# A change to a kernel

A Trainium2 kernel in raw Bass. Each change is traced through the code before it is run; then its result is given, and at the end why.

## The inputs

From the reference program:

~~~python
kernel_name = 'mk_lm_tower_d2_tok_ids512_r4_522131'
~~~

The reference program's inputs, by name, type and shape:

~~~text
x: int32 [64, 256]
L0_tok_weight: float32 [8000, 128]
L0_attn_Wqkv: float32 [384, 128]
L0_attn_temperature: float32 [8, 1, 1]
L0_attn_Wproj: float32 [128, 128]
L0_attn_bproj: float32 [128]
L0_ffn_W_router: float32 [128, 32]
L0_ffn_b_router: float32 [32]
L0_ffn_W_up: float32 [8, 128, 341]
L0_ffn_b_up: float32 [8, 341]
L0_ffn_W_down: float32 [32, 341, 128]
L0_ffn_b_down: float32 [32, 128]
L1_attn_Wq: float32 [128, 1024]
L1_attn_Wk: float32 [128, 1024]
L1_attn_Wv: float32 [128, 1024]
L1_attn_Wo: float32 [1024, 128]
L1_attn_bo: float32 [128]
L1_ffn_gate_w: float32 [128, 8]
L1_ffn_gate_b: float32 [8]
L1_ffn_w1: float32 [8, 128, 256]
L1_ffn_b1: float32 [8, 256]
L1_ffn_w2: float32 [8, 256, 128]
L1_ffn_b2: float32 [8, 128]
~~~

## The kernel

This version passes the check below. Parts that the changes do not touch are left out, as marked.

~~~python
from contextlib import ExitStack
import concourse.bass as bass
from concourse import mybir
F32 = mybir.dt.float32
F16 = mybir.dt.float16
F32R = mybir.dt.float32r
BF16 = mybir.dt.bfloat16
U32 = mybir.dt.uint32
U16 = mybir.dt.uint16
I32 = mybir.dt.int32
ALU = mybir.AluOpType
ACT = mybir.ActivationFunctionType
AX = mybir.AxisListType
P = 128
C = 128
NTOK = 64 * 256
# ... lines 17 to 26 left out
H1 = 8
E1, F1 = 8, 256
BIG = 1e30
UT = P
PORTS = ((0, 13), (13, 21), (21, 26), (26, 32))
NK = len(PORTS)
XR, WR, YR = 11, 6, 4
REGS = [(g1 - g0) * TG * P + UT for g0, g1 in PORTS]
AREAS = [E1 * (r + UT) for r in REGS]
BASES = [sum(AREAS[:k]) for k in range(NK)]
# ... lines 37 to 42 stand in the diff
    return [k for k, (g0, g1) in enumerate(PORTS) if g0 <= g < g1][0]
# ... lines 44 to 51 stand in the diff
            steps.append(unit)
    return steps, at
def first(i):
    return isinstance(i, int) and i == 0
class Steps:
    def __init__(self, eng, sem, base=0):
        self.eng, self.sem, self.base, self.n = eng, sem, base, 0
    def done(self, ins):
        ins.then_inc(self.sem, 1)
        self.n += 1
    def wait(self):
        self.eng.wait_ge(self.sem, self.base + self.n)
def lm_tower(nc, x, L0_tok_weight, L0_attn_Wqkv, L0_attn_temperature, L0_attn_Wproj, L0_attn_bproj,
# ... lines 65 to 67 left out
    with ExitStack() as ctx:
        def sb(name, shape, dt=F32):
            return ctx.enter_context(nc.sbuf_tensor(name, shape, dt))
        def sem(name):
            return ctx.enter_context(nc.semaphore(name))
# ... lines 73 to 79 left out
        spread_rows = nc.dram_tensor("spread_rows", (sum(AREAS), XW), F32).ap()
        bundle = nc.dram_tensor("bundle", (E1, P, WB), F32).ap()
# ... lines 82 to 86 left out
        ident = sb("ident", [P, P])
# ... lines 88 to 106 left out
        ids = sb("ids", [P, NT], U32)
        vo_place = sb("vo_place", [P, 4, 2 * TG * C])
        pr_place = sb("pr_place", [P, 3, 2 * TG * C])
        def group_view(place, k):
            return place[:, k].rearrange("p (q j c) -> p q j c", q=2, j=TG)
        idst = sb("idst", [P, 4, TG], U32)
        xg = vo_place[:, 0:2].rearrange("p k (q j c) -> p (k q) j c", q=2, j=TG)
# ... lines 114 to 119 left out
        xn = group_view(vo_place, 2)
        xT = vo_place[:, 3].rearrange("p (q t) -> p q t", q=2)
        kk = group_view(pr_place, 0)
# ... lines 123 to 126 left out
        oo = group_view(pr_place, 1)
        oT = pr_place[:, 2].rearrange("p (q t) -> p q t", q=2)
# ... lines 129 to 138 left out
        before = sb("before", [P, P])
# ... lines 140 to 142 left out
        half16 = vo_place[:, 0:2].rearrange("p k n -> p (k n)").bitcast(U16)
        thr = sb("thr", [P, 1])
        thrh = sb("thrh", [P, 1])
        thrw = sb("thrw", [P, 2], U32)
# ... lines 147 to 167 left out
        idx = sb("idx", [P, 4, TG], U32)
# ... lines 169 to 193 left out
        vo = vo_place[:].rearrange("p (q j) n -> p q j n", q=2)
# ... lines 195 to 197 left out
        pr_flat = pr_place[:].rearrange("p k n -> p (k n)")
# ... lines 199 to 204 left out
        b1n = sb("b1n", [E1, F1])
# ... lines 206 to 209 left out
        xr4s = [kb[:, o:o + 8 * XW].rearrange("p (k j c) -> p k j c", k=2, j=TG) for o in (0, 1552)]
# ... lines 211 to 216 left out
        topi = sb("topi", [P, TG, 8], U32)
# ... lines 218 to 222 left out
        row0 = sb("row0", [P, NK, E1], I32)
        desti = sb("desti", [P, 2, TG], I32)
        dest = sb("dest", [P, 2, TG])
        nextrow = sb("nextrow", [P, NK, E1])
# ... lines 227 to 229 left out
        pos = sb("pos", [P, 2, TG], U32)
        padrow = sb("padrow", [P, XW])
        ends = sb("ends", [1, NK, E1], U32)
        ui = sb("ui", [P, NK], I32)
        uf = sb("uf", [P, NK])
        row0f = sb("row0f", [P, NK, E1])
        nun = sb("nun", [P, E1])
        nuni = sb("nuni", [P, E1], U32)
        cun = sb("cun", [P, E1])
        past = sb("past", [P, E1])
        ux = sb("ux", [P, 1])
        ur = sb("ur", [P, 1])
        unit_x = sb("unit_x", [P, NK], U32)
        unit_r = sb("unit_r", [P, NK], U32)
        pcf = pc[:].rearrange("p e t -> p (e t)")
        b2s = pcf[:, 3072:4096].rearrange("p (x c) -> p x c", x=E1)
# ... lines 246 to 254 stand in the diff
        with ExitStack() as early:
            def sbe(name, shape):
                return early.enter_context(nc.sbuf_tensor(name, shape, F32))
            wqn = sbe("wqn", [P, H1 * C])
            wkn = sbe("wkn", [P, H1 * C])
            wvn = sbe("wvn", [P, H1 * C])
            won = sbe("won", [P, H1, C])
        wqk_part = [sb(f"wqk_part{k}", [P, H1, C], F32R) for k in range(2)]
        wvo_part = [sb(f"wvo_part{k}", [P, H1, C], F32R) for k in range(2)]
# ... lines 264 to 355 left out
        head_mm = sem("head_mm")
        h3_ready = sem("h3_ready")
        h3_out = [sem(f"h3_out{p}") for p in range(2)]
        NB = NTOK // (2 * P)
        GBANK, VBANK, SBANK, TBANK, OBANK = 0, 2, (3, 4), 5, 1
        S_LAG, N_LAG, T_LAG, O_LAG = 1, 2, 3, 4
        def there(u, count=NB * H1):
# ... lines 363 to 372 left out
        lg4_ready = sem("lg4_ready")
        gap_ready = sem("gap_ready")
        gap_exp = sem("gap_exp")
        mask_ready = sem("mask_ready")
        rank_mm = sem("rank_mm")
        rank_read = sem("rank_read")
        twice = sem("twice")
        pos_ready = sem("pos_ready")
        spread = sem("spread")
        padded = sem("padded")
# ... lines 383 to 388 stand in the diff
        yw_ready = sem("yw_ready")
        upu_mm = sem("upu_mm")
        hTu_ready = sem("hTu_ready")
        yu_ready = sem("yu_ready")
        z_out = [sem(f"z_out{q}") for q in range(YR)]
        z_in = [sem(f"z_in{p}") for p in range(2)]
        res_step = sem("res_step")
        res_ready = sem("res_ready")
        out_done = [sem(f"out_done{p}") for p in range(2)]
        NU = E0 // 4
        NP = NG // 2
        STEPS, STEP_AT = place_steps()
        INSIDE = len(STEP_AT)
# ... lines 402 to 407 stand in the diff
            return bank[7] if c < INSIDE else bank[(7, 5)[(c - INSIDE) % 2]]
        def free_at(c):
            return c if c <= INSIDE else c - 1
        def given(t, q):
            return 16 * len([v for v in range(t) if v % YR == q])
        HALF = NG * P // 2
        HIGH = 14
# ... lines 415 to 421 stand in the diff
        def rounds(eng, one):
            for w in range(2):
                one(0, w)
            for v in range(1, NP // 2 - 1):
                for w in range(2):
                    one(v, w)
            for w in range(2):
                one(NP // 2 - 1, w)
        def within(i):
            return not isinstance(i, int) or 0 <= i < NP
        block = ctx.enter_context(nc.Block())
        @block.sync
        def _(sp):
# ... lines 435 to 450 left out
            def store_rows(g, p):
                sp.wait_ge(p_ready, g + 1)
                sp.dma_start(xrow_g[bass.ds(g, 1)].rearrange("a p j c -> (a p) j c"), xr[:, p]).then_inc(stored_x[p], 16)
            def one(v, w):
# ... lines 455 to 458 left out
                for p in range(2):
                    g = 2 * i + p
                    sp.wait_ge(h1_ready, g + 1)
                    sp.dma_start(hbuf_g[bass.ds(g, 1)].rearrange("a p j c -> (a p) j c"), h1[:, p]).then_inc(stored[p], 16)
# ... lines 463 to 468 left out
            def load_up(u, p):
                sp.dma_start(wup[:, p], L0_ffn_W_up[bass.ds(u, 1)].rearrange("a h f -> (a h) f")).then_inc(wup_in[p], 16)
            def load_down(e, p):
                w = L0_ffn_W_down[bass.ds(e, 1)].rearrange("a f h -> (a f) h")
                sp.dma_start(wdn[:, p, 0:2], w[0:2 * P].rearrange("(k p) h -> p k h", p=P)).then_inc(wdn_in[p], 16)
                sp.dma_start(wdn[0:FCH[2], p, 2], w[2 * P:FF]).then_inc(wdn_in[p], 16)
                sp.dma_start(wdn[FCH[2]:FCH[2] + 1, p, 2], L0_ffn_b_down[bass.ds(e, 1)]).then_inc(wdn_in[p], 16)
# ... lines 476 to 487 left out
            def load_h2(n, p):
                sp.dma_start(hx[:, p], hbuf_b[bass.ds(n, 1)].rearrange("a p j c -> (a p) j c")).then_inc(h2_in[p], 16)
# ... lines 490 to 496 left out
            sp.wait_ge(consts4, 10 + 3 * NK)
            for k in range(NK):
                sp.dma_start(spread_rows[BASES[k] + E1 * REGS[k]:BASES[k] + AREAS[k]].rearrange("(j p) c -> p j c", p=P),
                             padrow[:].unsqueeze(1).to_broadcast([P, E1, XW])).then_inc(w_d2, 16)
            def make_bundle():
                sp.wait_ge(w_d2, 16 * (3 + NK))
                sp.wait_ge(b1_ready, 1)
                place = bundle.rearrange("x p c -> p x c")
                sp.dma_start(place[:, :, 0:F1], w1s).then_inc(bundled, 16)
                sp.dma_start(place[:, :, F1:F1 + 2 * C], w2s).then_inc(bundled, 16)
                sp.dma_start(place[:, :, F1 + 2 * C:F1 + 2 * C + 2], b1T[:]).then_inc(bundled, 16)
                sp.dma_start(place[:, :, F1 + 2 * C + 2:WB], b2s).then_inc(bundled, 16)
            def pad_regions(k):
                g1 = PORTS[k][1]
                sp.wait_ge(table_step, PER_TABLE * k + 1)
                for e in range(E1):
                    end = sp.value_load(ends[0:1, k, e:e + 1], min_val=0, max_val=BASES[k] + E1 * REGS[k] - UT)
                    sp.dma_start(spread_rows[bass.ds(end, UT)], padrow[:]).then_inc(padded, 16)
                sp.wait_ge(bundled, 64)
                sp.wait_ge(padded, 16 * E1 * (k + 1))
# ... lines 517 to 532 stand in the diff
                    sp.dma_start(out_g[bass.ds(c - 2, 1)].rearrange("a p j c -> (a p) j c"), res[:, c % 2]).then_inc(out_done[c % 2], 16)
                if c < NG:
                    k = portion(c)
                    if c == PORTS[k][0]:
                        for q in range(YR):
                            sp.wait_ge(z_out[q], given(UNIT0[k + 1], q))
                        for q in range(2):
                            sp.wait_ge(h3_out[q], 16 * PORTS[k][1])
                    sp.dma_start(zx[:, c % 2], zbuf_g[bass.ds(c, 1)].rearrange("a p j c -> (a p) j c")).then_inc(z_in[c % 2], 16)
                    sp.dma_start(h3x[:, c % 2], h3buf_g[bass.ds(c, 1)].rearrange("a p j c -> (a p) j c")).then_inc(z_in[c % 2], 16)
            def store_h(n):
                sp.wait_ge(h3_ready, n + 1)
                sp.dma_start(h3buf_b[bass.ds(n, 1)].rearrange("a p j c -> (a p) j c"), h3[:, n % 2]).then_inc(h3_out[n % 2], 16)
            for u in range(NB * H1):
                n, h = u // H1, u % H1
                i, p = n // 2, n % 2
                if h == 1 and n + 2 < NB:
# ... lines 550 to 554 left out
                if u == 2 * H1:
                    make_bundle()
                for k in range(NK):
                    if (i, p, h) == (PORTS[k][1] + 1, 1, 4):
                        pad_regions(k)
                if u + 2 in STEP_AT and STEPS[STEP_AT[u + 2]][0] is not None:
                    load_unit(STEPS[STEP_AT[u + 2]][0])
                if u in RESULT_AT:
                    turn_result(RESULT_AT[u])
            store_h(NB - 1)
# ... lines 565 to 572 stand in the diff
                    turn_result(late + 2)
            for c in range(PORTS[NK - 1][0], NG + 2):
                turn_result(c)
            for p in range(2):
                sp.wait_ge(out_done[p], 16 * (NG // 2))
        @block.gpsimd
        def _(pool):
            pool.memset(ident[:], 0.0).then_inc(consts, 1)
            pool.memset(ones[:], 1.0).then_inc(consts, 1)
            pool.memset(head[:], 1.0).then_inc(consts, 1)
            pool.memset(vv[:, :, :, C:C + 1], 1.0).then_inc(consts, 1)
            pool.wait_ge(consts, 4)
            pool.affine_select(out=ident[:], in_=ident[:], compare_op=ALU.not_equal, fill=1.0, base=0,
# ... lines 586 to 611 left out
            pool.memset(padrow[:, C + 1:XW].bitcast(U32), NOWHERE).then_inc(consts4, 1)
            for k in range(NK):
                pool.iota(row0[:, k], pattern=[[REGS[k], E1]], base=BASES[k], channel_multiplier=0).then_inc(consts4, 1)
                pool.iota(ui[:, k:k + 1], pattern=[[0, 1]], base=BASES[k], channel_multiplier=UT).then_inc(consts4, 1)
            pool.wait_ge(consts4, 4 + 2 * NK)
            pool.tensor_copy(which[:], whichi[:]).then_inc(consts4, 1)
            for k in range(NK):
# ... lines 619 to 625 left out
            pool.tensor_copy(identb[:], ident[:]).then_inc(consts4, 1)
            pool.wait_ge(consts4, 12 + 3 * NK)
# ... lines 628 to 630 left out
            def gather(g, w, p):
                q = 2 * w + p
                pool.tensor_copy(idst[:, q], ids[:, bass.ds(TG * g, TG)]).then_inc(idst_ready, 1)
                pool.wait_ge(idst_ready, g + 1)
                pool.nop(nofuse=True)
                for j in range(TG):
                    pool.indirect_dma_start(out=xg[:, q, j], out_offset=None, in_=L0_tok_weight,
                                            in_offset=bass.IndirectOffsetOnAxis(ap=idst[:, q, j:j + 1], axis=0))\
# ... lines 639 to 645 left out
            def keep_probs(g, p):
                pool.wait_ge(p_ready, g + 1)
                pool.nop(nofuse=True)
                pool.tensor_copy(pa[:, bass.ds(g * TG, TG)], pg[:, p]).then_inc(pa_ready, 1)
# ... lines 650 to 670 left out
            def take(e, q):
# ... lines 672 to 674 left out
                for c in range(TG):
                    pool.indirect_dma_start(out=xe[:, p, c], out_offset=None, in_=xrow,
                                            in_offset=bass.IndirectOffsetOnAxis(ap=idx[:, q, c:c + 1], axis=0))\
                        .then_inc(xe_in[p], 16)
            def give(e, p, q):
                pool.wait_ge(ye_ready, e + 1)
                pool.nop(nofuse=True)
                for c in range(TG):
                    pool.indirect_dma_start(out=hbuf, out_offset=bass.IndirectOffsetOnAxis(ap=idx[:, q, c:c + 1], axis=0),
                                            in_=ye[:, p, c], in_offset=None, compute_op=ALU.add).then_inc(added[p], 16)
# ... lines 685 to 710 left out
            def scatter(g, k, j):
# ... lines 712 to 715 left out
                pool.indirect_dma_start(out=spread_rows, out_offset=bass.IndirectOffsetOnAxis(ap=pos[:, k, j:j + 1], axis=0),
                                        in_=xr4s[g % 2][:, k, j], in_offset=None).then_inc(spread, 16)
            def residual(n):
                i, p = n // 2, n % 2
                pool.wait_ge(h2_in[p], 16 * (i + 1))
                if n >= 2:
                    pool.wait_ge(h3_ready, n - 1)
                pool.tensor_tensor(hb[:, p], hx[:, p], bo[:].unsqueeze(1).to_broadcast([P, 2, C]), ALU.add)\
                    .then_inc(hb_ready, 1)
            def give_unit(t):
# ... lines 726 to 732 stand in the diff
                if c >= 2:
                    pool.wait_ge(out_done[c % 2], 16 * (c // 2))
                pool.tensor_tensor(res[:, c % 2], zx[:, c % 2, :, 0:C], zx[:, c % 2, :, C:2 * C], ALU.add).then_inc(res_step, 1)
            def add_residual(c):
                pool.wait_ge(res_step, c + 1)
                pool.tensor_tensor(res[:, c % 2], res[:, c % 2], h3x[:, c % 2], ALU.add).then_inc(res_ready, 1)
            for u in range(NB * H1):
                n, h = u // H1, u % H1
                i, p = n // 2, n % 2
# ... lines 742 to 746 left out
                if u - 2 in STEP_AT and STEPS[STEP_AT[u - 2]][2] is not None:
                    give_unit(STEPS[STEP_AT[u - 2]][2])
# ... lines 749 to 761 left out
            for t in range(UNIT0[NK - 1], UNIT0[NK]):
                give_unit(t)
            for q in range(YR):
                pool.wait_ge(z_out[q], given(UNIT0[NK], q))
        @block.scalar
        def _(act):
            act.wait_ge(consts, 7)
            act.wait_ge(prep_t, 5)
            act.activation(ids[:], bank[0][:, 0:P], ACT.Copy).then_inc(ids_ready, 1)
            act.activation(wqkvT[:], bank[1][:, 0:3 * C], ACT.Copy).then_inc(prep_c, 1)
            act.activation(wprojT[:], bank[2][:, 0:C], ACT.Copy).then_inc(prep_c, 1)
            act.wait_ge(prep_t, 7)
            act.activation(headc[:], bank[3][:, 0:H0], ACT.Copy).then_inc(prep_c, 1)
            act.activation(mtemp[:], bank[4][:, 0:P], ACT.Copy).then_inc(prep_c, 1)
            def normalise(dst, src, a):
                for j in range(TG):
                    ins = act.activation(dst[:, j, 0:C], src[:, j], ACT.Identity, bias=nm[:, a, j:j + 1], scale=rs[:, a, j:j + 1])
# ... lines 779 to 787 left out
            def second_turned(g, p):
                act.wait_ge(x2T_mm, g + 1)
                act.activation(x2T[:, p], bank[4 * p + 3][:, :], ACT.Copy).then_inc(x2T_ready, 1)
# ... lines 791 to 793 left out
            def probs_turned(g, p):
                act.wait_ge(pT_mm, g + 1)
                act.activation(kb[:, bass.ds(g * P, P)], bank[4 * p + 3][:, 0:P], ACT.Copy).then_inc(pT_ready, 1)
            def one(v, w):
                i = 2 * v + w
                g0, r0 = 2 * i, 2 * (i - 1)
                for p in range(2):
                    act.wait_ge(xT_mm, g0 + p + 1)
                    act.activation(xT[:, p], bank[4 * p][:, :], ACT.Copy).then_inc(xT_ready, 1)
                for p in range(2):
                    for m in range(2):
                        b2 = bank[4 * p + 1 + m][:, :].rearrange("p (j n) -> p j n", j=2)
                        act.wait_ge(kv_mm, 2 * (g0 + p) + m + 1)
                        act.activation(kk[:, p, 2 * m:2 * m + 2], b2[:, :, 0:C], ACT.Relu).then_inc(kv_ready, 1)
                        act.activation(vv[:, p, 2 * m:2 * m + 2, 0:C], b2[:, :, C:2 * C], ACT.Copy).then_inc(kv_ready, 1)
# ... lines 809 to 811 left out
                for p in range(2):
                    act.wait_ge(q_mm, g0 + p + 1)
                    act.activation(qT[:, p], bank[4 * p][:, :], ACT.Relu).then_inc(q_ready, 1)
# ... lines 815 to 823 left out
                for p in range(2):
                    act.wait_ge(oT_mm, g0 + p + 1)
                    act.activation(oT[:, p], bank[4 * p + 1][:, :], ACT.Copy).then_inc(oT_ready, 1)
# ... lines 827 to 841 left out
            for k in range(0, 8, 2):
                act.wait_ge(pcT_mm, k + 1)
                act.activation(pc[:, 4 * k:4 * k + 4], bank[k][:, :].rearrange("p (e t) -> p e t", e=4), ACT.Copy).then_inc(pc_ready, 1)
            act.wait_ge(bup_mm, 1)
            act.activation(bupT[:, 0:2], bank[1][:, 0:16].rearrange("p (k u) -> p k u", k=2), ACT.Copy).then_inc(bup_ready, 1)
            act.activation(bupT[0:FCH[2], 2], bank[1][0:FCH[2], 16:24], ACT.Copy).then_inc(bup_ready, 1)
            words = kb[:].bitcast(U16)
            act.wait_ge(pT_ready, NG)
            act.activation(half16[:, HALF:2 * HALF], words[:, 2 * HALF + 1::2], ACT.Copy).then_inc(cnt_act_ready, 1)
            act.wait_ge(cnt_act_ready, 1)
            for b in range(COUNTS - 1):
                act.wait_ge(cand_ready, b + 1)
                act.activation(junk[:, HALF:2 * HALF], half16[:, HALF:2 * HALF], ACT.Sign, bias=candc[:, 0:1], scale=-1.0,
                               accum_out=cnta[:, 0:1]).then_inc(cnt_act_ready, 1)
                h, part = b // 3, b % 3
                if h < H1 and part == 1:
                    act.wait_ge(wT_mm, h + 1)
                    act.activation(wT[:], bank[2][:, 0:3 * C].rearrange("p (k c) -> p k c", k=3), ACT.Copy).then_inc(wT_ready, 1)
                if 1 <= h <= H1 and part == 0:
                    act.wait_ge(fold_mm, h)
                    act.activation(wqk[:, h - 1], bank[3][:, 0:C], ACT.Copy, scale=float(C) ** -0.5).then_inc(fold_ready, 1)
                    act.activation(wvo[:, h - 1], bank[3][:, C:2 * C], ACT.Copy).then_inc(fold_ready, 1)
                if b == 3 * H1 + 1:
                    act.wait_ge(b1_mm, 1)
                    act.activation(b1T[:].rearrange("p x k -> p k x"), bank[2][:, 0:2 * E1].rearrange("p (k x) -> p k x", k=2), ACT.Copy).then_inc(b1_ready, 1)
            act.wait_ge(bup_ready, 2)
            act.wait_ge(consts2, 10)
            def rows_turned(e):
                act.wait_ge(xeT_mm, e + 1)
                act.activation(xeT[:], bank[0][:, :], ACT.Copy).then_inc(xeT_ready, 1)
            def hidden(v, last):
                if not first(v):
                    act.wait_ge(ac_ready, 12 * v)
                act.activation(bupg[:, 0:2], bupT[:, 0:2, bass.ds(v, 1)].rearrange("p k a -> p (k a)"), ACT.Copy).then_inc(bup_ready, 1)
                act.activation(bupg[0:FCH[2], 2:3], bupT[0:FCH[2], 2, bass.ds(v, 1)], ACT.Copy).then_inc(bup_ready, 1)
                act.wait_ge(bup_ready, 4 + 2 * v)
                for q in range(4):
                    e = 4 * v + q
                    for k in range(3):
                        act.wait_ge(up_mm, 3 * e + k + 1)
                        act.activation(ac[0:FCH[k], k], bank[1 + k][0:FCH[k], :], ACT.Silu, bias=bupg[0:FCH[k], k:k + 1])\
# ... lines 883 to 890 left out
            def turned(n, p):
                act.wait_ge(xT3_mm, n + 1)
                act.activation(xT3[:, p], bank[VBANK][:, 0:2 * P], ACT.Copy)
                act.activation(x_part[0][:, p], bank[VBANK][:, 0:2 * P], ACT.Copy).then_inc(xT3_ready, 1)
            def exps(u, h):
# ... lines 896 to 899 left out
                act.activation(pr[:, h % 4, 0:P], s2[:, 0:P], ACT.Exp, bias=nmax[:, h % 4, 0:1],
                               accum_out=rsum[:, h % 4, 0:1])
                act.activation(pr[:, h % 4, P:3 * P], s2[:, P:3 * P], ACT.Exp, bias=nmax[:, h % 4, 1:2],
                               accum_out=rsum[:, h % 4, 1:2]).then_inc(exp_ready, 1)
            act.wait_ge(fold_ready, 2 * H1)
            act.activation(wqk_part[0][:], wqk[:], ACT.Copy).then_inc(part_ready, 1)
            act.activation(wvo_part[0][:], wvo[:], ACT.Copy).then_inc(part_ready, 1)
            turned(0, 0)
            def gates_turned(g):
                act.wait_ge(xT4_mm, g + 1)
                act.activation(xT4, bank[GBANK][:, :], ACT.Copy).then_inc(xT4_ready, 1)
            def gaps(g):
                act.wait_ge(gap_ready, g + 1)
                act.activation(tw[:, 1], gap[:], ACT.Exp).then_inc(gap_exp, 1)
            def unit_step(c):
                x, up, down = STEPS[c]
                act.wait_ge(xy_mm, c + 1)
                if x is not None:
                    act.activation(xTu[:, x % 2], xy_bank(c)[:, 0:P], ACT.Copy).then_inc(xTu_ready, 1)
# ... lines 919 to 931 stand in the diff
                    n = 2 * i + p
                    for h in range(H1):
                        u = H1 * n + h
                        if u - 1 in STEP_AT:
                            unit_step(STEP_AT[u - 1])
                        if (p, h) == (1, 1) and there(i - 1):
                            gates_turned(i - 1)
                        if h % 2 == 0:
                            act.wait_ge(g_mm, 4 * n + h // 2 + 1)
                            act.activation(gT[:, h // 2 % 2], bank[GBANK][:, :], ACT.Copy).then_inc(g_ready, 1)
                        if h < 4:
                            act.wait_ge(vo_mm, 4 * n + h + 1)
                            act.activation(vo[:, p, h % 2, (h // 2) * 512:(h // 2 + 1) * 512], bank[VBANK][:, :], ACT.Copy)\
                                .then_inc(vo_ready, 1)
                        if h == 5 and not (last and p == 1):
                            turned(n + 1, 1 - p)
                        if there(u - S_LAG):
                            exps(u - S_LAG, (h - S_LAG) % H1)
                        if (p, h) == (1, 5) and there(i - 1):
                            gaps(i - 1)
            heads(0, False)
            for i in range(1, NB // 2 - 1):
                heads(i, False)
            heads(NB // 2 - 1, True)
# ... lines 956 to 962 stand in the diff
            dve.wait_ge(w_in, 16 * 7)
            dve.tensor_copy(idrowf[:], idrow[:]).then_inc(prep_c, 1)
            dve.wait_ge(consts, 7)
            dve.tensor_scalar(headt[:], head[:], temp[:, 0:1], None, ALU.mult).then_inc(prep_c, 1)
            def stats(src, a, steps):
                for j in range(TG):
                    steps.done(dve.bn_stats(st[:, a, j], src[:, j]))
                steps.wait()
                dve.nop(nofuse=True)
                for j in range(TG):
# ... lines 973 to 975 left out
            def inv_sqrt(k, steps, v, y, t, h):
# ... lines 977 to 980 left out
                elif k == 1:
                    ins = dve.tensor_scalar(t.bitcast(U32), h.bitcast(U32), 1, None, ALU.logical_shift_right)
                elif k == 2:
                    ins = dve.tensor_scalar(y.bitcast(I32), t.bitcast(I32), -1.0, float(0x5F3759DF), ALU.mult, ALU.add)
                elif k == 3:
                    ins = dve.tensor_scalar(h, h, -0.5, None, ALU.mult)
                elif k % 3 == 1:
                    ins = dve.tensor_tensor(t, y, y, ALU.mult)
                elif k % 3 == 2:
                    ins = dve.tensor_tensor(t, t, h, ALU.mult)
                else:
                    ins = dve.scalar_tensor_tensor(out=y, in0=t, scalar=1.5, in1=y, op0=ALU.add, op1=ALU.mult)
                steps.done(ins)
            def roots(a, b, steps, used):
                if used:
                    dve.wait_ge(xn_ready, used[0])
                    if used[1] is not None:
# ... lines 998 to 1001 left out
                dve.scalar_tensor_tensor(out=nm[:, a:b], in0=mv[:, a:b, :, 0], scalar=-1.0, in1=rs[:, a:b],
                                         op0=ALU.mult, op1=ALU.mult).then_inc(root_ready, 1)
# ... lines 1004 to 1018 left out
            def router_probs(g, p, steps):
# ... lines 1020 to 1027 left out
                dve.tensor_tensor(pg[:, p], lg[:, p], sm[:, p].unsqueeze(2).to_broadcast([P, TG, E0]), ALU.mult)
                dve.tensor_tensor(xr[:, p, :, C:ROW], lg[:, p], sm[:, p].unsqueeze(2).to_broadcast([P, TG, E0]), ALU.mult)\
# ... lines 1030 to 1034 left out
            def one(v, w):
# ... lines 1036 to 1047 left out
                for p in range(2):
                    s4 = bank[4 * p + 1][:, 0:2 * (C + 1)].rearrange("p (b n) -> p b n", b=2)
                    dve.wait_ge(kvs_mm, g0 + p + 1)
                    dve.tensor_tensor(md[:, p, :, 0:C], s4[:, :, 0:C], mtemp[:].unsqueeze(1).to_broadcast([P, 2, C]), ALU.mult)
                    dve.tensor_tensor(md[:, p, :, C:C + H0], headc[:].unsqueeze(1).to_broadcast([P, 2, H0]),
                                      s4[:, :, C:C + 1].to_broadcast([P, 2, H0]), ALU.mult).then_inc(md_ready, 1)
                for p in range(2):
# ... lines 1055 to 1063 left out
                    for m in range(2):
                        for j in range(2):
                            o5 = ob[m][:, j * (C + H0):j * (C + H0) + C].rearrange("p (h d) -> p h d", h=H0)
                            last = dve.tensor_tensor(oo[:, p, 2 * m + j].rearrange("p (h d) -> p h d", h=H0), o5,
                                                     den[:, p, 2 * m + j].unsqueeze(2).to_broadcast([P, H0, D0]), ALU.mult)
# ... lines 1069 to 1104 left out
            dve.tensor_scalar(lanesh[:], lanes[:], -0.5, None, ALU.mult)
# ... lines 1106 to 1112 left out
            def settle(b, bit):
# ... lines 1114 to 1117 left out
                find.done(dve.tensor_scalar(keep[:], bank[0][:, 0:1], need[:, 0:1], bit, ALU.is_ge, ALU.mult))
# ... lines 1119 to 1132 left out
            find.done(dve.tensor_scalar(need[:], bank[0][:, 0:1], -1.0, float(CAP - 4 * HALF), ALU.mult, ALU.add))
            dve.wait_ge(cnt_act_ready, HIGH + 2)
            find.wait()
            find.done(dve.scalar_tensor_tensor(out=half16, in0=half16, scalar=thrh[:, 0:1], in1=words[:, 0::2],
                                               op0=ALU.is_equal, op1=ALU.mult))
# ... lines 1138 to 1150 left out
            find.done(dve.tensor_scalar(quota[:], bank[0][:, 0:1], -1.0, float(CAP), ALU.mult, ALU.add))
            find.wait()
            dve.tensor_scalar(diag[:, 0], ident[0:E0, 0:E0], thrw[0:E0, 0:1].bitcast(F32), None, ALU.mult)
            dve.tensor_scalar(diag[:, 1], ident[0:E0, 0:E0], quota[0:E0, 0:1], None, ALU.mult).then_inc(diag_ready, 1)
# ... lines 1155 to 1159 left out
            def rank(e, n):
                v = pc[:, bass.ds(e, 1)].rearrange("p a t -> p (a t)")
                n.done(dve.tensor_scalar(sel[:, 0], v, tq[:, 0, bass.ds(e, 1)], None, ALU.is_gt))
                n.done(dve.tensor_scalar(sel[:, 1], v, tq[:, 0, bass.ds(e, 1)], None, ALU.is_equal))
                n.wait()
                dve.tensor_tensor_scan(cum[:, 0], ones[:], sel[:, 0], 0.0, ALU.mult, ALU.add)
                dve.tensor_tensor_scan(cum[:, 1], ones[:], sel[:, 1], 0.0, ALU.mult, ALU.add).then_inc(cum_ready, 1)
            def place(e, n):
# ... lines 1168 to 1170 left out
                q = tq[:, 1, bass.ds(e, 1)]
# ... lines 1172 to 1180 left out
                dve.scalar_tensor_tensor(out=oneh[:], in0=slot16[:], scalar=edge[:, 1:2], in1=from0[:],
                                         op0=ALU.is_lt, op1=ALU.mult).then_inc(oneh_ready, 1)
            def number(e, q, n, guard):
# ... lines 1184 to 1194 left out
                if guard is not None:
                    dve.wait_ge(added[q % 2], guard)
                dve.tensor_copy(idx[:, q], cnt4[:]).then_inc(idx_ready, 1)
            def gates(e, p, n, guard):
# ... lines 1199 to 1201 left out
                n.done(dve.tensor_copy(gate[:, p], xe[:, p, :, bass.ds(C + e, 1)].rearrange("p c a -> p (c a)")))
                n.wait()
            def weigh(e, p):
                dve.wait_ge(dn_mm, e + 1)
                dve.tensor_tensor(ye[:, p], bank[4][:, :].rearrange("p (c h) -> p c h", c=TG),
                                  gate[:, p].unsqueeze(2).to_broadcast([P, TG, C]), ALU.mult).then_inc(ye_ready, 1)
# ... lines 1208 to 1251 left out
            def prep_norm(n, p):
# ... lines 1253 to 1255 left out
                for j in range(2):
                    ins = dve.tensor_scalar(xn3[:, j], hx[:, p, j], mv3[:, j, 0:1], r3[:, 0, j:j + 1], ALU.subtract, ALU.mult)
# ... lines 1258 to 1266 left out
            def norm_first(u, h):
                dve.wait_ge(rinv_ready, u + 1)
                dve.tensor_scalar(pr[:, h % 4, 0:P], pr[:, h % 4, 0:P], rinv[:, h % 4, 0:1], None, ALU.mult)
            def norm_rest(u, h):
                dve.tensor_scalar(pr[:, h % 4, P:3 * P], pr[:, h % 4, P:3 * P], rinv[:, h % 4, 1:2], None, ALU.mult)\
                    .then_inc(pr_ready, 1)
            def turn(u, h):
                dve.wait_ge(prT_mm, u + 1)
                if not isinstance(u, int) or u >= 2:
                    dve.wait_ge(head_mm, u - 1)
                dve.tensor_copy(prT[:, h % 2], bank[TBANK][:, 0:3 * P]).then_inc(prT_ready, 1)
            gate_steps = {"per": 0}
            dve.wait_ge(consts4, 10 + 3 * NK)
# ... lines 1280 to 1295 left out
            def gate_norm(g):
# ... lines 1297 to 1300 left out
                for j in range(TG):
                    ins = dve.tensor_scalar(xr4s[g % 2][:, 0, j, 0:C], hh[:, j], mv4[:, j, 0:1], r4[:, 0, j:j + 1], ALU.subtract, ALU.mult)
# ... lines 1303 to 1331 left out
            def gate_weights(g):
# ... lines 1333 to 1336 left out
                n_.done(dve.tensor_copy(xr4[:, :, :, C + 1:XW].bitcast(U32).rearrange("p k j a -> p k (j a)"), dest[:]))
# ... lines 1338 to 1341 left out
                n_.done(dve.tensor_tensor(tw[:, 1], tw[:, 1], tw[:, 0], ALU.mult))
                n_.wait()
                n_.done(dve.tensor_copy(xr4[:, :, :, C:C + 1].rearrange("p k j a -> p k (j a)"), tw[:]))
            def gate_place(g):
# ... lines 1346 to 1351 left out
                for k in range(2):
                    ins = dve.tensor_tensor(posm[:, k], hit[:, k], rk[:], ALU.mult)
# ... lines 1354 to 1373 left out
            def finish(n, q, i, p):
                dve.wait_ge(head_mm, H1 * n + H1)
# ... lines 1376 to 1381 left out
            def table(k, r):
# ... lines 1383 to 1388 left out
                elif r == 1:
                    n_.done(dve.tensor_scalar(nuni[:], nun[:], float(UT - 1), None, ALU.add))
# ... lines 1391 to 1394 left out
                elif r == 4:
                    n_.done(dve.tensor_tensor_scan(cun[:], ones[:, 0:E1], nun[:], 0.0, ALU.mult, ALU.add))
                    n_.done(dve.tensor_scalar(nun[:], nun[:], -float(UT), float(REGS[k]), ALU.mult, ALU.add))
                elif r == 5:
                    n_.done(dve.tensor_scalar(past[:], cun[:], slotc[:, 0:1], None, ALU.is_le, ALU.add, accum_out=ux[:, 0:1]))
                    n_.wait()
                    n_.done(dve.tensor_tensor(past[:], past[:], nun[:], ALU.mult))
                else:
                    n_.done(dve.tensor_scalar(unit_x[:, k:k + 1], ux[:], float(E1 - 1), None, ALU.min))
                    n_.done(dve.tensor_reduce(ur[:], past[:], AX.X, ALU.add))
                    n_.wait()
                    dve.tensor_tensor(unit_r[:, k:k + 1], uf[:, k:k + 1], ur[:], ALU.add).then_inc(table_ready, 1)
                    assert n_.n == PER_TABLE
            def unit_out(c):
                down = STEPS[c][2]
                if down is None:
                    return
                dve.wait_ge(yw_ready, down + 1)
# ... lines 1413 to 1420 stand in the diff
                    n = 2 * i + p
                    for h in range(H1):
                        u = H1 * n + h
                        if h in (1, 2, 3) and not (last and p == 1):
                            root = [prep_root, 5 * (h - 1)]
                        elif p == 0 and h in (5, 6, 7) and there(i - 1):
                            root = [gate_root, 5 * (h - 5)]
                        else:
                            root = [None, 0]
                        def root_step(root=root):
# ... lines 1431 to 1464 left out
                        for k in range(NK):
# ... lines 1466 to 1472 left out
            for i in range(2, NB // 2 - 1):
                slots(i, False)
            slots(NB // 2 - 1, True)
            U = NB * H1
# ... lines 1477 to 1486 left out
            finish(NB - 1, 1, NB // 2, 0)
# ... lines 1488 to 1496 left out
            for r in range(TABLE_PARTS):
                table(NK - 1, r)
# ... lines 1499 to 1507 left out
            for c in range(INSIDE, len(STEPS)):
                unit_out(c)
                for r in range(3):
                    if c - INSIDE == (4, 27, 38)[r] and late + r < PORTS[NK - 1][0]:
                        results(late + r)
            for c in range(PORTS[NK - 1][0], NG):
                results(c)
        @block.tensor
        def _(pe):
# ... lines 1517 to 1519 left out
            pe.transpose(bank[0][:, 0:P], idrowf[:], ident[:]).then_inc(prep_t, 1)
            for k in range(3):
                pe.transpose(bank[1][:, k * P:(k + 1) * P], wqkv_n[:, k], ident[:]).then_inc(prep_t, 1)
            pe.transpose(bank[2][:, 0:P], wproj_n[:], ident[:]).then_inc(prep_t, 1)
            pe.transpose(bank[3][:, 0:H0], head[:], ident[0:H0, 0:H0]).then_inc(prep_t, 1)
            pe.matmul(bank[4][:, 0:P], headt[:], head[:], start=True, stop=True).then_inc(prep_t, 1)
            pe.wait_ge(prep_c, 6)
            def second_turn(g, p):
# ... lines 1528 to 1530 left out
                for j in range(TG):
                    ins = pe.transpose(bank[4 * p + 3][:, j * P:(j + 1) * P], xr[:, p, j, 0:C], ident[:])
# ... lines 1533 to 1539 left out
            def turn_probs(g, p):
                pe.wait_ge(p_ready, g + 1)
                pe.transpose(bank[4 * p + 3][:, 0:P], pg[:, p].rearrange("p j e -> p (j e)"), ident[:]).then_inc(pT_mm, 1)
            def one(v, w):
                i = 2 * v + w
                g0, r0 = 2 * i, 2 * (i - 1)
                for p in range(2):
                    pe.wait_ge(xn_ready, g0 + p + 1)
                    for j in range(TG):
                        ins = pe.transpose(bank[4 * p][:, j * P:(j + 1) * P], xn[:, p, j], ident[:])
# ... lines 1550 to 1584 left out
                for p in range(2):
                    pe.wait_ge(o_ready, g0 + p + 1)
                    for j in range(TG):
                        ins = pe.transpose(bank[4 * p + 1][:, j * P:(j + 1) * P], oo[:, p, j], ident[:])
# ... lines 1589 to 1606 left out
            for k in range(8):
                for j in range(4):
                    ins = pe.transpose(bank[k][:, j * P:(j + 1) * P], pa[:, :, 4 * k + j], ident[:])
# ... lines 1610 to 1612 left out
            for k in range(3):
                ins = pe.transpose(bank[1][0:FCH[k], 8 * k:8 * k + 8], bup_n[:, k * P:k * P + FCH[k]], ident[0:8, 0:8])
# ... lines 1615 to 1626 left out
            for b in range(COUNTS):
                count(b)
                h, part = b // 3, b % 3
                if h < H1 and part == 0:
                    if h > 0:
                        pe.wait_ge(wT_ready, h)
                    for k, w in enumerate((wqn, wkn, wvn)):
                        ins = pe.transpose(bank[2][:, k * C:(k + 1) * C], w[:, h * C:(h + 1) * C], ident[:])
# ... lines 1635 to 1641 left out
                if b == 3 * H1:
                    pe.wait_ge(wT_ready, H1)
                    for k in range(2):
                        ins = pe.transpose(bank[2][:, k * E1:(k + 1) * E1], b1n[:, k * P:(k + 1) * P], ident[0:E1, 0:E1])
# ... lines 1646 to 1664 left out
            def turn_rows(e, p, guard):
                pe.wait_ge(xe_in[p], guard)
                for c in range(TG):
                    ins = pe.transpose(bank[0][:, c * P:(c + 1) * P], xe[:, p, c, 0:C], ident[:])
# ... lines 1669 to 1699 left out
            pe.wait_ge(consts4, 13 + 3 * NK)
# ... lines 1701 to 1703 left out
            def turned(n):
# ... lines 1705 to 1707 left out
                for j in range(2):
                    ins = pe.transpose(bank[VBANK][:, j * P:(j + 1) * P], xn3[:, j], ident[:])
# ... lines 1710 to 1721 left out
            def turns(u, h):
# ... lines 1723 to 1725 left out
                for k in range(3):
                    ins = pe.transpose(bank[TBANK][:, k * P:(k + 1) * P], pr[:, h % 4, k * P:(k + 1) * P], ident[:])
                ins.then_inc(prT_mm, 1)
            def sums(u, h, p, n):
# ... lines 1730 to 1734 left out
                        pe.wait_ge(h3_ready, n)
                v0, v1 = (vo[:, p, j, h * C:(h + 1) * C] for j in range(2))
                pe.matmul(o[:, 0:P], prT[:, h % 2, 0:P], v0, start=(h == 0), stop=False, skip_group_check=True)
                pe.matmul(o[:, P:2 * P], prT[:, h % 2, P:2 * P], v0, start=False, stop=False, skip_group_check=True)
                pe.matmul(o[:, P:2 * P], prT[:, h % 2, 2 * P:3 * P], v1, start=False, stop=(h == H1 - 1),
                          skip_group_check=True).then_inc(head_mm, 1)
            def unit_step(c):
                x, up, down = STEPS[c]
                if upto(free_at(c), 0):
                    pe.wait_ge(xTu_ready, upto(free_at(c), 0))
# ... lines 1745 to 1756 stand in the diff
                    pe.wait_ge(xTu_ready, up + 1)
# ... lines 1758 to 1764 stand in the diff
                for p in range(2):
                    n = 2 * i + p
                    for h in range(H1):
                        u = H1 * n + h
                        if h == 0:
                            pe.wait_ge(parts_split, n + 3)
                        if (p, h) == (1, 1) and there(i - 1):
                            pe.wait_ge(g_ready, 4 * n + 1)
                            gate_turn(i - 1)
# ... lines 1774 to 1809 left out
            def gate_turn(g):
                pe.wait_ge(xn4_ready, g + 1)
                for j in range(TG):
                    ins = pe.transpose(bank[GBANK][:, j * P:(j + 1) * P], xr4s[g % 2][:, 0, j, 0:C], ident[:])
# ... lines 1814 to 1831 left out
            for i in range(2, NB // 2 - 1):
                slots(i, False)
            slots(NB // 2 - 1, True)
            U = NB * H1
            scores(U - 1, H1 - 1, 1, NB - 1)
            turns(U - 3, H1 - 3)
            sums(U - 4, H1 - 4, 1, NB - 1)
            turns(U - 2, H1 - 2)
            sums(U - 3, H1 - 3, 1, NB - 1)
            turns(U - 1, H1 - 1)
            sums(U - 2, H1 - 2, 1, NB - 1)
            sums(U - 1, H1 - 1, 1, NB - 1)
# ... lines 1844 to 1849 left out
            pe.wait_ge(h3_ready, NB)
            for c in range(INSIDE, len(STEPS)):
# ... lines 1852 to 1871 left out
~~~

## The check

Each version is built for the chip and then run in the instruction-level simulator with its race detector on. The run must end, and the outputs must be finite and agree with the reference within bounds. A version can fail by a data race, a semaphore race, a deadlock, NaN or inf, wrong values, a read of memory that it has not written, or a refusal by the build. The simulator fills memory that was never written with NaN and refuses most reads of bytes that still belong to an earlier tile.

## Change 1, to the kernel above

~~~diff
--- before.py
+++ after.py
@@ -37,6 +37,8 @@
 NUNS = [2 * TG * (g1 - g0) + E1 for g0, g1 in PORTS]
 UNIT0 = [sum(NUNS[:k]) for k in range(NK + 1)]
 WB = F1 + 2 * C + 2 + C
+LAGS = (0, 1, 3)
+END0, ER = UNIT0[NK - 1], 12
 XW = C + 2
 NOWHERE = 1 << 20
 def portion(g):
@@ -44,8 +46,8 @@
 def place_steps():
     steps, at = [], {}
     for k, (g0, g1) in enumerate(PORTS):
-        for r in range(NUNS[k] + 2):
-            unit = [UNIT0[k] + r - d if 0 <= r - d < NUNS[k] else None for d in range(3)]
+        for r in range(NUNS[k] + LAGS[2]):
+            unit = [UNIT0[k] + r - d if 0 <= r - d < NUNS[k] else None for d in LAGS]
             slot = (g1 + 2) * 2 * H1 + r
             if slot < NTOK // (2 * P) * H1:
                 at[slot] = len(steps)
@@ -246,9 +248,19 @@
         xu = kb[:, 2592:2592 + XR * XW].rearrange("p (u c) -> p u c", u=XR)
         wu = pa[:].rearrange("p j e -> p (j e)")[:, 0:WR * WB].rearrange("p (u c) -> p u c", u=WR)
         xTu = pcf[:, 0:256].rearrange("p (u t) -> p u t", u=2)
-        hTu = pcf[:, 256:768].rearrange("p (u k t) -> p u k t", u=2, k=2)
-        yw = pcf[:, 768:1024].rearrange("p (u c) -> p u c", u=2)
-        yu = pcf[:, 1024:1536].rearrange("p (u c) -> p u c", u=YR)
+        hTu = pcf[:, 256:1024].rearrange("p (u k t) -> p u k t", u=3, k=2)
+        yw = pcf[:, 1024:1280].rearrange("p (u c) -> p u c", u=2)
+        yu = pcf[:, 1280:1792].rearrange("p (u c) -> p u c", u=YR)
+        vof = vo_place[:].rearrange("p k n -> p (k n)")
+        xu_end = pr_place[:].rearrange("p k n -> p (k n)")[:, 0:ER * XW].rearrange("p (u c) -> p u c", u=ER)
+        wu_end = vof[:, 0:6 * WB].rearrange("p (u c) -> p u c", u=6)
+        def xu_at(t):
+            return xu[:, t % XR] if t < END0 else xu_end[:, (t - END0) % ER]
+        def wu_at(t):
+            if t < END0:
+                return wu[:, t % WR]
+            q = (t - END0) % ER
+            return wu[:, q] if q < WR else wu_end[:, q - WR]
         zx = junk[:].bitcast(F32).rearrange("p (q j c) -> p q j c", q=2, j=TG)
         h3x = pcf[:, 2048:3072].rearrange("p (q j c) -> p q j c", q=2, j=TG)
         res = pcf[:, 3072:4096].rearrange("p (q j c) -> p q j c", q=2, j=TG)
@@ -383,6 +395,10 @@
         table_step = sem("table_step")
         table_ready = sem("table_ready")
         xu_in = [sem(f"xu_in{q}") for q in range(WR)]
+        end_in = xu_in + [sem(f"end_in{q}") for q in range(WR, ER)]
+        def end_there(j):
+            q = j % ER
+            return 32 * (j // ER + 1 + (len(range(q, END0, WR)) if q < WR else 0))
         xy_mm = sem("xy_mm")
         xTu_ready = sem("xTu_ready")
         bundled = sem("bundled")
@@ -402,6 +418,8 @@
         PER_TABLE = 11
         def upto(c, d):
             return sum(st[d] is not None for st in STEPS[:max(c, 0)])
+        def portion_of(t):
+            return [k for k in range(NK) if UNIT0[k] <= t < UNIT0[k + 1]][0]
         def xy_bank(c):
             return bank[6] if c < INSIDE else bank[(6, 1)[(c - INSIDE) % 2]]
         def up_bank(c):
@@ -415,7 +433,7 @@
         COUNTS = HIGH + 1 + 16 + 1
         RESULT_AT = {}
         for k, (g0, g1) in enumerate(PORTS):
-            ended = (g1 + 2) * 2 * H1 + NUNS[k] + 2 + 6
+            ended = (g1 + 2) * 2 * H1 + NUNS[k] + LAGS[2] + 6
             for g in range(g0, g1):
                 if ended + 4 * (g - g0) + 3 < NB * H1:
                     RESULT_AT[ended + 4 * (g - g0)] = g
@@ -517,16 +535,25 @@
                 sp.wait_ge(spread, 128 * g1)
                 sp.wait_ge(table_ready, k + 1)
             def load_unit(t):
-                k = [k for k in range(NK) if UNIT0[k] <= t < UNIT0[k + 1]][0]
+                k = portion_of(t)
                 j = t - UNIT0[k]
                 if t >= WR:
                     sp.wait_ge(yu_ready, t - WR + 1)
                 if t >= XR:
                     sp.wait_ge(z_out[(t - XR) % YR], given(t - XR + 1, (t - XR) % YR))
                 r = sp.value_load(unit_r[j:j + 1, k:k + 1], min_val=0, max_val=BASES[k] + AREAS[k] - UT)
-                sp.dma_start(xu[:, t % XR], spread_rows[bass.ds(r, UT)]).then_inc(xu_in[t % WR], 16)
+                sp.dma_start(xu_at(t), spread_rows[bass.ds(r, UT)]).then_inc(xu_in[t % WR], 16)
                 e = sp.value_load(unit_x[j:j + 1, k:k + 1], min_val=0, max_val=E1 - 1)
-                sp.dma_start(wu[:, t % WR], bundle[bass.ds(e, 1)].rearrange("a p c -> (a p) c")).then_inc(xu_in[t % WR], 16)
+                sp.dma_start(wu_at(t), bundle[bass.ds(e, 1)].rearrange("a p c -> (a p) c")).then_inc(xu_in[t % WR], 16)
+            def load_end(t):
+                j = t - END0
+                if j >= ER:
+                    sp.wait_ge(z_out[(t - ER) % YR], given(t - ER + 1, (t - ER) % YR))
+                r = sp.value_load(unit_r[j:j + 1, NK - 1:NK], min_val=0, max_val=BASES[NK - 1] + AREAS[NK - 1] - UT)
+                sp.dma_start(xu_at(t), spread_rows[bass.ds(r, UT)]).then_inc(end_in[j % ER], 16)
+                if j >= WR and j % 2 == 0:
+                    e = sp.value_load(unit_x[j:j + 1, NK - 1:NK], min_val=0, max_val=E1 - 1)
+                    sp.dma_start(wu_at(t), bundle[bass.ds(e, 1)].rearrange("a p c -> (a p) c")).then_inc(end_in[j % ER], 16)
             def turn_result(c):
                 if c >= 2:
                     sp.wait_ge(res_ready, c - 1)
@@ -565,8 +592,10 @@
             late = len(RESULT_AT)
             turn_result(late)
             pad_regions(NK - 1)
+            sp.wait_ge(yu_ready, END0)
+            sp.wait_ge(head_mm, NB * H1)
             for t in range(UNIT0[NK - 1], UNIT0[NK]):
-                load_unit(t)
+                load_end(t)
                 if t - UNIT0[NK - 1] == 2 * XR and late + 1 < PORTS[NK - 1][0]:
                     turn_result(late + 1)
                 if t - UNIT0[NK - 1] == 3 * XR and late + 2 < PORTS[NK - 1][0]:
@@ -726,7 +755,7 @@
                 pool.wait_ge(yu_ready, t + 1)
                 pool.nop(nofuse=True)
                 pool.indirect_dma_start(out=zbuf, out_offset=bass.IndirectOffsetOnAxis(
-                    ap=xu[:, t % XR, C + 1:XW].bitcast(U32), axis=0), in_=yu[:, t % YR], in_offset=None,
+                    ap=xu_at(t)[:, C + 1:XW].bitcast(U32), axis=0), in_=yu[:, t % YR], in_offset=None,
                     bounds_check=2 * NTOK - 1, oob_is_err=False).then_inc(z_out[t % YR], 16)
             def add_rows(c):
                 pool.wait_ge(z_in[c % 2], 32 * (c // 2 + 1))
@@ -919,13 +948,13 @@
                 if down is not None:
                     if down >= 2:
                         act.wait_ge(yu_ready, down - 1)
-                    act.activation(yw[:, down % 2], xy_bank(c)[:, P:2 * P], ACT.Copy, scale=xu[:, down % XR, C:C + 1])\
+                    act.activation(yw[:, down % 2], xy_bank(c)[:, P:2 * P], ACT.Copy, scale=xu_at(down)[:, C:C + 1])\
                         .then_inc(yw_ready, 1)
                 if up is not None:
                     act.wait_ge(upu_mm, up + 1)
                     for k in range(2):
-                        ins = act.activation(hTu[:, up % 2, k], up_bank(c)[:, k * P:(k + 1) * P], ACT.Relu,
-                                             bias=wu[:, up % WR, F1 + 2 * C + k:F1 + 2 * C + k + 1])
+                        ins = act.activation(hTu[:, up % 3, k], up_bank(c)[:, k * P:(k + 1) * P], ACT.Relu,
+                                             bias=wu_at(up)[:, F1 + 2 * C + k:F1 + 2 * C + k + 1])
                     ins.then_inc(hTu_ready, 1)
             def heads(i, last):
                 for p in range(2):
@@ -956,7 +985,23 @@
             exps(NB * H1 - 1, H1 - 1)
             gates_turned(NG - 1)
             gaps(NG - 1)
+            def load_weights(t):
+                j = t - END0
+                if j >= ER:
+                    act.wait_ge(yu_ready, t - ER + 1)
+                e = act.value_load(unit_x[j:j + 1, NK - 1:NK], min_val=0, max_val=E1 - 1)
+                act.dma_start(wu_at(t), bundle[bass.ds(e, 1)].rearrange("a p c -> (a p) c")).then_inc(end_in[j % ER], 16)
+            act.wait_ge(table_ready, NK)
+            act.wait_ge(yu_ready, END0)
+            for j in range(WR):
+                load_weights(END0 + j)
+            act.wait_ge(head_mm, NB * H1)
             for c in range(INSIDE, len(STEPS)):
+                x = STEPS[c][0]
+                if x is not None:
+                    ahead = x + WR - 1
+                    if (ahead - END0) % 2 and ahead - END0 >= WR and ahead < UNIT0[NK]:
+                        load_weights(ahead)
                 unit_step(c)
         @block.vector
         def _(dve):
@@ -1413,8 +1458,8 @@
                 if down >= YR:
                     dve.wait_ge(z_out[down % YR], 16 * (down // YR))
                 dve.nop(nofuse=True)
-                dve.scalar_tensor_tensor(out=yu[:, down % YR], in0=wu[:, down % WR, F1 + 2 * C + 2:WB],
-                                         scalar=xu[:, down % XR, C:C + 1], in1=yw[:, down % 2], op0=ALU.mult, op1=ALU.add)\
+                dve.scalar_tensor_tensor(out=yu[:, down % YR], in0=wu_at(down)[:, F1 + 2 * C + 2:WB],
+                                         scalar=xu_at(down)[:, C:C + 1], in1=yw[:, down % 2], op0=ALU.mult, op1=ALU.add)\
                     .then_inc(yu_ready, 1)
             def slots(i, last):
                 for p in range(2):
@@ -1745,12 +1790,15 @@
                 if upto(free_at(c), 2):
                     pe.wait_ge(yw_ready, upto(free_at(c), 2))
                 if x is not None:
-                    pe.wait_ge(xu_in[x % WR], 32 * (x // WR + 1))
-                    ins = pe.transpose(xy_bank(c)[:, 0:P], xu[:, x % XR, 0:C], ident[:])
+                    if x < END0:
+                        pe.wait_ge(xu_in[x % WR], 32 * (x // WR + 1))
+                    else:
+                        pe.wait_ge(end_in[(x - END0) % ER], end_there(x - END0))
+                    ins = pe.transpose(xy_bank(c)[:, 0:P], xu_at(x)[:, 0:C], ident[:])
                 if down is not None:
                     pe.wait_ge(hTu_ready, down + 1)
                     for k in range(2):
-                        ins = pe.matmul(xy_bank(c)[:, P:2 * P], hTu[:, down % 2, k], wu[:, down % WR, F1 + k * C:F1 + (k + 1) * C],
+                        ins = pe.matmul(xy_bank(c)[:, P:2 * P], hTu[:, down % 3, k], wu_at(down)[:, F1 + k * C:F1 + (k + 1) * C],
                                         start=(k == 0), stop=(k == 1))
                 ins.then_inc(xy_mm, 1)
                 if up is not None:
@@ -1758,7 +1806,7 @@
                     if upto(free_at(c), 1):
                         pe.wait_ge(hTu_ready, upto(free_at(c), 1))
                     for k in range(2):
-                        ins = pe.matmul(up_bank(c)[:, k * P:(k + 1) * P], wu[:, up % WR, k * P:(k + 1) * P], xTu[:, up % 2],
+                        ins = pe.matmul(up_bank(c)[:, k * P:(k + 1) * P], wu_at(up)[:, k * P:(k + 1) * P], xTu[:, up % 2],
                                         start=True, stop=True)
                     ins.then_inc(upu_mm, 1)
             def slots(i, last):
~~~

### Trace

1. Hunks in order.
 - `LAGS = (0, 1, 3)`, `END0`, `ER = 12`: constants.
 - `place_steps`: `NUNS[k] + LAGS[2]` steps per portion, with down lagging 3.
 - Views: `hTu` gets 3 slots, `yw`/`yu` move within `pcf`, new `xu_end` on `pr_place` and `wu_end` on `vo_place`.
 - `end_in` (reuses `xu_in` for q < 6), `end_there`, `portion_of`.
 - `ended` becomes `(g1 + 2) * 2 * H1 + NUNS[k] + LAGS[2] + 6`, which feeds `RESULT_AT`.
 - sync: `load_unit` uses the helpers, new `load_end`, two new waits before the last loads.
 - gpsimd: the offset comes from `xu_at(t)`.
 - scalar: `up % 3`, the helpers, `load_weights` on the scalar queue.
 - vector and tensor: the helpers, `end_in` waits, `% 3`.

2. Constants. `spread` is awaited at `128 * g1`, and each scatter adds 16, so there are 8 = 2·TG per group and TG = 4. NG = 32, NB = 64, NB·H1 = 512. NUNS = 112, 72, 48, 56; UNIT0 = 0, 112, 184, 232, 288; END0 = 232. XW = 130, WB = 642.

3. Slots. Portion 0 covers 240..354, portion 1 368..442, portion 2 448..498; portion 3 starts at 544, past 512. No two collide. INSIDE = 115 + 75 + 51 = 241, and len(STEPS) = 300.

4. Does `hTu[:, up % 3]` get overwritten too soon? At step r scalar writes unit r-1, whose slot last held unit r-4. The tensor engine read unit r-4 at step r-1. Scalar first passes `act.wait_ge(xy_mm, c + 1)`, raised by step c's transpose or last down matmul, and the Trainium skill's TensorE page says matmuls complete in program order. The tensor read waits `hTu_ready >= down + 1`. That closes it.

5. `pcf` widths: `hTu` 768 ends at 1024, `yw` ends at 1280, `yu` at 1792, below `h3x` at 2048. Views of columns 1536..1791 in left-out lines cannot be seen.

6. Is `xu_end` (columns 0..1559 of `pr_place`) still read by attention? sync passes `head_mm >= 512`, raised by the last `sums`, after which prior tensor reads of `pr` and `prT` are complete. It also passed `pad_regions(NK - 1)`, which awaits `spread` and `table_ready` at 4, after the last gate work. `wu_end` needs 6·642 = 3852 of 4096 columns, all inside `vo`; scalar waits `head_mm` before its first write there (j = 7), and sync before j = 6. On the printed lines both are closed.

7. Semaphore counts of `end_in`. Before unit 232, `xu_in[0]` holds 39·32 and `xu_in[4]` 38·32; `len(range(q, END0, WR))` gives the same 39 and 38. For j = 0, rows come from sync (16) and weights from scalar (16): target 32·40. For j = 12 the rows wait for `z_out` of unit t-12, which follows the tensor wait on j = 0. Coverage of weights: j < 6 by the first scalar loop; odd j from 7 (x = 2) to 55 (x = 50) by `ahead`; even j >= 6 by sync. No unit lacks weights.

8. Slot reuse for weights. Scalar at odd j >= 12 waits `yu_ready >= t - ER + 1`, so unit t-12's last vector read is past. Sync's even j waits for that unit's `z_out`, which comes later still. No cycle appears: at step r scalar asks for unit r-7's result, whose down step was r-4.

9. `act.value_load(unit_x...)`: scalar waits `table_ready` at 4. Vector writes `unit_x` through `n_.done`, runs `n_.wait()`, then raises `table_ready` with `unit_r`. The bytes are written. DMA from the scalar queue is HWDGE, which the skill's DMA page allows.

10. PSUM reuse: `upto(free_at(c), ...)` counts from STEPS itself, so the longer lag enters. At c = 242 it covers all inside steps; at c = 243 it covers step 241. Closed.

11. `RESULT_AT`: does the longer `ended` move the boundary? New values:
 - k = 0: 240 + 112 + 9 = 361; last group 361 + 48 + 3 = 412 < 512, so 13 groups.
 - k = 1: 368 + 72 + 9 = 449; last 449 + 28 + 3 = 480, so 8 groups.
 - k = 2: 448 + 48 + 9 = 505; g = 21 gives 508 < 512 and is kept; g = 22 gives 509 + 3 = 512, which is not below 512.
 - k = 3: starts past 512.

 Total 22. Before, k = 2 had `ended` = 504, and g = 22 gave 511 < 512, so the total was 23. `late = len(RESULT_AT)` therefore falls from 23 to 22.

12. What does the tail of sync cover with late = 22? `turn_result(late)` is 22; in the load loop `turn_result(late + 1)` is 23 at j = 22 and `turn_result(late + 2)` is 24 at j = 33. Then `for c in range(PORTS[NK - 1][0], NG + 2)` starts at 26. Index 25 is called nowhere. With late = 23 the three calls were 23, 24, 25, exactly meeting 26. The vector tail matches: `results(late + r)` for r = 0..2 gives at most 24, then 26..31.

13. Effect of the missing 25. `turn_result(c)` stores `out_g` row c-2 and loads `zx` and `h3x` of c. Group 23 is therefore never stored and group 25 never loaded. `out_done[1]` gets one increment of 16 per odd stored group: 1, 3, ..., 21, 25, ..., 31 at most, 15 in all, or 240. The last wait on sync is `sp.wait_ge(out_done[p], 16 * (NG // 2))` = 256, which can never be met.

14. The stop comes earlier than that. `turn_result(26)` waits `res_ready >= 25`, met by results 0..24, and loads group 26. `turn_result(27)` waits 26. `add_residual(26)` waits `res_step >= 27`, but `add_rows` has run for 0..24 and 26, which makes 26. `add_rows(27)` would need `z_in[1] >= 32 * 14` from a load that sync has not issued. Sync waits on `res_ready`, and the result path waits on `res_step`. Left-out lines carry the exact issue order of these calls, yet step 13 holds on any order, since sync's calls are all printed.

15. Weighing. The buffer reuse in steps 4 to 10 holds on the printed lines; unseen views of `pcf` and `pr_place` are only possible faults. The skipped `turn_result(25)` is certain on every schedule: the tail handled exactly three late groups, and there are now four (22..25). The forecast is that the run stops with sync waiting for ever on `res_ready` or, at the latest, on `out_done[1]`.

Verdict before the run: it deadlocks (chance of passing: 3 in 100).

### Result

The version deadlocked.

~~~text
DeadlockException: Deadlock detected!
simulate(): machine quiescent with 6 timeline(s) still parked — deadlock:
  Core 0: DVE waits for an instruction of its own.
  Core 0: DVE is stuck at I-37593 (TensorTensor, kernel.py:1551): res_step (Sem251) is 26 and must be >= 27. DVE I-37596 (TensorTensor, kernel.py:1549) would add 1, but comes 2 instructions after this wait, on the same engine; 4 more instructions would add to it.
  Core 0: PE is stuck at I-55165 (EventSemaphore, just after kernel.py:1801): barrier_Pool_Activation_PE_DVE_SP_release (Sem97) is 0 and must be >= 1. PL I-55172 (EventSemaphore) would add 4, but comes 1 instruction after I-55171, where PL is stuck.
  Core 0: ACT is stuck at I-55163 (EventSemaphore, just after kernel.py:951): barrier_Pool_Activation_PE_DVE_SP_release (Sem97) is 0 and must be >= 1. PL I-55172 (EventSemaphore) would add 4, but comes 1 instruction after I-55171, where PL is stuck.
  Core 0: SP is stuck at I-9406 (DMACopy, kernel.py:560): res_ready (Sem252) is 25 and must be >= 26. DVE I-37593 (TensorTensor, kernel.py:1551) would add 1, but DVE is stuck at it; 5 more instructions would add to it.
  Core 0: PL is stuck at I-55171 (EventSemaphore): barrier_Pool_Activation_PE_DVE_SP_gather (Sem96) is 2 and must be >= 4. SP I-55168 (Drain, just after kernel.py:560) would add 1, but comes 19 instructions after I-9406, where SP is stuck; 1 more instruction would add to it.
~~~

## Trying a fix

Steps 11 to 13 found it: index 25 is skipped. In the message DVE, in result 26, sees `res_step` at 26 and needs 27; SP, in `turn_result(27)`, sees `res_ready` at 25 and needs 26. Both tails must resume after `late + 2`.

~~~diff
--- before.py
+++ after.py
@@ -601,5 +601,5 @@
                 if t - UNIT0[NK - 1] == 3 * XR and late + 2 < PORTS[NK - 1][0]:
                     turn_result(late + 2)
-            for c in range(PORTS[NK - 1][0], NG + 2):
+            for c in range(min(late + 3, PORTS[NK - 1][0]), NG + 2):
                 turn_result(c)
             for p in range(2):
@@ -1556,5 +1556,5 @@
                     if c - INSIDE == (4, 27, 38)[r] and late + r < PORTS[NK - 1][0]:
                         results(late + r)
-            for c in range(PORTS[NK - 1][0], NG):
+            for c in range(min(late + 3, PORTS[NK - 1][0]), NG):
                 results(c)
         @block.tensor
~~~

With `late` at 22 both loops start at 25, so every index is handled once and each `out_done` reaches 256. `turn_result(25)` waits for result 23, which vector runs at its tail step 27, so no cycle forms. It also stores group 23 before slot 1 of `res` is reused. The remaining risk is a left-out line that counts late groups, or a late race hidden by the stop; both look small, since the unit work had already finished. Chance of passing: 88 in 100.

The patched version passed the check.

The pass confirms that both tails now cover index 25, and the fault is cured; the patched version was not run on a chip. Lags, buffers and queues of the change stay. Group 25 comes after the last unit loads on sync and the last `unit_out` on vector. "Both tails must resume after `late + 2`" is too strong: a fourth late call in each tail's loop would also cover 25. The two hunks were tested only together.

## Why change 1 failed

The rule is the code's own: `res_step` and `res_ready` count calls, while their waits go by group index, so every late group needs its call on both engines, sync and vector. Before the change `ended` was 504 for portion 2, group 22 passed the cutoff at 511, and `late` was 23, so three late calls met 26 exactly. A chip would hang too, since the needed increments are missing from or behind the waits in program order (not run).

The trace in hindsight. The forecast was right. Steps 11 and 12 decided it, and step 14 foresaw the pair of waits in the message. Its counts are right, but it gives the adds of groups 26 and 27 the names `add_rows` and `add_residual`, which are defined in the Pool block; the message shows that DVE issues them.

Steps 11 to 13 hold on recounting. Step 14's issue order rested on left-out lines; the message confirms it, with DVE parked in front of its own later increment.

Steps 5 and 6 left open unseen views of `pcf` and `pr_place`. The patched version passes with the same buffers, which settles them for the checker.

To carry over. When a schedule constant changes and a list length derived from it sets where hand-written tail calls begin, recount the list at its cutoff and check that the tail still covers every index up to the next range exactly once.
